# Front-phase hand-over to the recurrence: reordered Vector layernorm and residual work, and filler matmuls on TensorE

A Trainium2 kernel in raw Bass, reviewed for correctness before it was run.

## The reference

~~~python
import numpy as np
import jax
import jax.numpy as jnp
def _softmax(x, axis=-1):
    return jax.nn.softmax(x, axis=axis)
def _gelu(x):
    return jax.nn.gelu(x, approximate=True)
def _silu(x):
    return jax.nn.silu(x)
def _sigmoid(x):
    return jax.nn.sigmoid(x)
def _layernorm(x, axis=-1, eps=1e-05):
    m = jnp.mean(x, axis=axis, keepdims=True)
    v = jnp.var(x, axis=axis, keepdims=True)
    return (x - m) / jnp.sqrt(v + eps)
def _scatter_add(tgt, idx, src, axis=0):
    return tgt.at[idx].add(src)
def _segment_sum(src, seg, n):
    return jax.ops.segment_sum(src, seg, n)
kernel_name = 'mk_xattn_ffn_d2_seqx_r8_8b6f01'
def setup_inputs(seed: int=0):
    np.random.seed(seed)
    _w = jnp.asarray
    def _rec_inputs():
        import jax
        import jax.numpy as jnp
        _rk = jax.random.key(seed)
        x = -0.0003929 + 0.9999 * jax.random.normal(jax.random.fold_in(_rk, 1), (4, 256, 512), jnp.float32)
        _lenS = 256 - jax.random.randint(jax.random.fold_in(_rk, 7), (4,), 0, max(1, 256 // 4) + 1, jnp.int32)
        _lenS2 = 64 - jax.random.randint(jax.random.fold_in(_rk, 8), (4,), 0, max(1, 64 // 4) + 1, jnp.int32)
        _ctx_1024P = jax.random.normal(jax.random.fold_in(_rk, 11), (4, 16, 128), jnp.float32)
        _ctx_1024c = jax.random.dirichlet(jax.random.fold_in(_rk, 511), 0.3 * jnp.ones((16,), jnp.float32), (4, 64))
        _ctx_1024t = jnp.einsum('bsk,bkd->bsd', _ctx_1024c, _ctx_1024P)
        _ctx_1024t = _ctx_1024t * jax.lax.rsqrt(jnp.mean(jnp.square(_ctx_1024t)) + 1e-12) * 0.953939
        ctx_1024 = -1.39393e-06 + 0.999914 * (_ctx_1024t + 0.3 * jax.random.normal(jax.random.fold_in(_rk, 611), (4, 64, 128), jnp.float32))
        _validS = jnp.arange(256)[None, :] < _lenS[:, None]
        _validS2 = jnp.arange(64)[None, :] < _lenS2[:, None]
        _causal = jnp.tril(jnp.ones((256, 256), dtype=bool))
        mask_SxS2_ff0 = jnp.where(jnp.ones((256, 64), dtype=bool), 0.0, -1000000000.0).astype(jnp.float32)
        return (x, ctx_1024, _lenS2, mask_SxS2_ff0)
    x, ctx_1024, _lenS2, mask_SxS2_ff0 = _rec_inputs()
    def _L0_xattn_setup():
        import math
        import jax, jax.numpy as jnp
        import numpy as np
        N_HEADS = 32
        N_KV_HEADS = 8
        N_REP = N_HEADS // N_KV_HEADS
        HEAD_DIM = 512 // N_HEADS
        key = jax.random.key(seed)
        kq, kk, kv = jax.random.split(key, 3)
        B, S, T = (2, 256, 256)
        q = jax.random.normal(kq, (B, S, N_HEADS * HEAD_DIM), dtype=jnp.float32)
        k = jax.random.normal(kk, (B, T, N_KV_HEADS * HEAD_DIM), dtype=jnp.float32)
        v = jax.random.normal(kv, (B, T, N_KV_HEADS * HEAD_DIM), dtype=jnp.float32)
        mask = jnp.zeros((S, T), dtype=jnp.float32)
        return {'q': q, 'k': k, 'v': v, 'start_pos': 0, 'mask': mask}
    _L0_xattn_all = _L0_xattn_setup()
    _L0_xattn_in = {k: v for k, v in _L0_xattn_all.items() if k in ()}
    del _L0_xattn_all
    def _L0_ffn_setup():
        import jax, jax.numpy as jnp
        import numpy as np
        H = 512
        I = 1792
        G = 128
        def dequant(q, s, g=G):
            O, In = q.shape
            return (q.reshape(O, In // g, g).astype(s.dtype) * s[:, :, None]).reshape(O, In)
        key = jax.random.key(seed)
        ks = jax.random.split(key, 7)
        x = jax.random.normal(ks[0], (2, 256, H), dtype=jnp.float32)
        def mk_qlinear(kq, ksc, out_d, in_d):
            q = jax.random.randint(kq, (out_d, in_d), -8, 8, dtype=jnp.int32)
            s = jax.random.uniform(ksc, (out_d, in_d // G), dtype=jnp.float32, minval=0.005, maxval=0.02)
            return (q, s)
        gate_q, gate_s = mk_qlinear(ks[1], ks[2], I, H)
        up_q, up_s = mk_qlinear(ks[3], ks[4], I, H)
        down_q, down_s = mk_qlinear(ks[5], ks[6], H, I)
        return {'x': x, 'gate_q': gate_q, 'gate_s': gate_s, 'up_q': up_q, 'up_s': up_s, 'down_q': down_q, 'down_s': down_s}
    _L0_ffn_all = _L0_ffn_setup()
    _L0_ffn_in = {k: v for k, v in _L0_ffn_all.items() if k in ('gate_q', 'gate_s', 'up_q', 'up_s', 'down_q', 'down_s')}
    del _L0_ffn_all
    def _L1_xattn_setup():
        import jax, jax.numpy as jnp
        import numpy as np
        from jax import lax
        B, T, L, H, C = (32, 64, 128, 64, 512)
        A, FCH, K = (64, 10, 101)
        def _sig(z):
            return jnp.tanh(z * 0.5) * 0.5 + 0.5
        key = jax.random.key(seed)
        ks = jax.random.split(key, 20)
        sc = 0.02
        n = lambda k, sh: jax.random.normal(k, sh, dtype=jnp.float32) * sc
        inp = {'hbatch': jax.random.normal(ks[0], (B, T, 2 * H), dtype=jnp.float32), 'targets': jax.random.normal(ks[1], (B, L, C), dtype=jnp.float32), 'L_sy': n(ks[2], (H, H)), 'L_gy_w': n(ks[3], (H, 2 * H)), 'L_gy_b': jnp.zeros((H,), jnp.float32), 'L_yy_w': n(ks[4], (C, H)), 'L_yy_b': jnp.zeros((C,), jnp.float32), 'L_ys': n(ks[5], (4 * H, C)), 'L_ss': n(ks[6], (4 * H, H)), 'L_gs_w': n(ks[7], (4 * H, 2 * H)), 'L_gs_b': jnp.zeros((4 * H,), jnp.float32), 'Wa_s': n(ks[8], (A, H)), 'Wa_h': n(ks[9], (A, 2 * H)), 'ba': jnp.zeros((A,), jnp.float32), 'conv_w': n(ks[10], (FCH, 1, K)), 'Wa_f': n(ks[11], (A, FCH)), 'va': n(ks[12], (A,)), 'lengths': jax.random.randint(ks[13], (B,), T // 2, T + 1)}
        return inp
    _L1_xattn_all = _L1_xattn_setup()
    _L1_xattn_in = {k: v for k, v in _L1_xattn_all.items() if k in ('L_sy', 'L_gy_w', 'L_gy_b', 'L_yy_w', 'L_yy_b', 'L_ys', 'L_ss', 'L_gs_w', 'L_gs_b', 'Wa_s', 'Wa_h', 'ba', 'conv_w', 'Wa_f', 'va')}
    del _L1_xattn_all
    def _L1_ffn_setup():
        import jax, jax.numpy as jnp
        import numpy as np
        NUM_EXPERTS = 16
        TOP_K = 2
        INTER = 56
        key = jax.random.key(seed)
        k1, k2, k3, k4, k5 = jax.random.split(key, 5)
        B, S, H = (4, 256, 512)
        scale = 0.02
        return {'hid': jax.random.normal(k1, (B, S, H), dtype=jnp.float32), 'gate_w': jax.random.normal(k2, (NUM_EXPERTS, H), dtype=jnp.float32) * scale, 'u': jax.random.normal(k3, (NUM_EXPERTS * INTER, H), dtype=jnp.float32) * scale, 'g': jax.random.normal(k4, (NUM_EXPERTS * INTER, H), dtype=jnp.float32) * scale, 'd': jax.random.normal(k5, (H, NUM_EXPERTS * INTER), dtype=jnp.float32) * scale}
    _L1_ffn_all = _L1_ffn_setup()
    _L1_ffn_in = {k: v for k, v in _L1_ffn_all.items() if k in ('gate_w', 'u', 'g', 'd')}
    del _L1_ffn_all
    return {'x': x, 'ctx_1024': ctx_1024, '_lenS2': _lenS2, 'mask_SxS2_ff0': mask_SxS2_ff0, 'L0_ffn_gate_q': _L0_ffn_in['gate_q'], 'L0_ffn_gate_s': _L0_ffn_in['gate_s'], 'L0_ffn_up_q': _L0_ffn_in['up_q'], 'L0_ffn_up_s': _L0_ffn_in['up_s'], 'L0_ffn_down_q': _L0_ffn_in['down_q'], 'L0_ffn_down_s': _L0_ffn_in['down_s'], 'L1_xattn_L_sy': _L1_xattn_in['L_sy'], 'L1_xattn_L_gy_w': _L1_xattn_in['L_gy_w'], 'L1_xattn_L_gy_b': _L1_xattn_in['L_gy_b'], 'L1_xattn_L_yy_w': _L1_xattn_in['L_yy_w'], 'L1_xattn_L_yy_b': _L1_xattn_in['L_yy_b'], 'L1_xattn_L_ys': _L1_xattn_in['L_ys'], 'L1_xattn_L_ss': _L1_xattn_in['L_ss'], 'L1_xattn_L_gs_w': _L1_xattn_in['L_gs_w'], 'L1_xattn_L_gs_b': _L1_xattn_in['L_gs_b'], 'L1_xattn_Wa_s': _L1_xattn_in['Wa_s'], 'L1_xattn_Wa_h': _L1_xattn_in['Wa_h'], 'L1_xattn_ba': _L1_xattn_in['ba'], 'L1_xattn_conv_w': _L1_xattn_in['conv_w'], 'L1_xattn_Wa_f': _L1_xattn_in['Wa_f'], 'L1_xattn_va': _L1_xattn_in['va'], 'L1_ffn_gate_w': _L1_ffn_in['gate_w'], 'L1_ffn_u': _L1_ffn_in['u'], 'L1_ffn_g': _L1_ffn_in['g'], 'L1_ffn_d': _L1_ffn_in['d']}
def reference(x, ctx_1024, _lenS2, mask_SxS2_ff0, L0_ffn_gate_q, L0_ffn_gate_s, L0_ffn_up_q, L0_ffn_up_s, L0_ffn_down_q, L0_ffn_down_s, L1_xattn_L_sy, L1_xattn_L_gy_w, L1_xattn_L_gy_b, L1_xattn_L_yy_w, L1_xattn_L_yy_b, L1_xattn_L_ys, L1_xattn_L_ss, L1_xattn_L_gs_w, L1_xattn_L_gs_b, L1_xattn_Wa_s, L1_xattn_Wa_h, L1_xattn_ba, L1_xattn_conv_w, L1_xattn_Wa_f, L1_xattn_va, L1_ffn_gate_w, L1_ffn_u, L1_ffn_g, L1_ffn_d):
    import jax
    import jax.numpy as jnp
    def _L0_xattn_ref(q, k, v, start_pos, mask):
        import math
        import jax, jax.numpy as jnp
        import numpy as np
        N_HEADS = 32
        N_KV_HEADS = 8
        N_REP = N_HEADS // N_KV_HEADS
        HEAD_DIM = 512 // N_HEADS
        b, s, _ = q.shape
        t = k.shape[1]
        xq = q.reshape(b, s, N_KV_HEADS, N_REP, HEAD_DIM)
        xk = k.reshape(b, t, N_KV_HEADS, HEAD_DIM)
        xv = v.reshape(b, t, N_KV_HEADS, HEAD_DIM)
        scores = jnp.einsum('bsgrd,btgd->bgrst', xq, xk) / math.sqrt(HEAD_DIM)
        scores = scores + mask
        probs = jax.nn.softmax(scores.astype(jnp.float32), axis=-1).astype(q.dtype)
        out = jnp.einsum('bgrst,btgd->bsgrd', probs, xv)
        return out.reshape(b, s, N_HEADS * HEAD_DIM)
    def _L0_ffn_ref(x, gate_q, gate_s, up_q, up_s, down_q, down_s):
        import jax, jax.numpy as jnp
        import numpy as np
        H = 512
        I = 1792
        G = 128
        def dequant(q, s, g=G):
            O, In = q.shape
            return (q.reshape(O, In // g, g).astype(s.dtype) * s[:, :, None]).reshape(O, In)
        Wg = dequant(gate_q, gate_s)
        Wu = dequant(up_q, up_s)
        Wd = dequant(down_q, down_s)
        gate_score = jax.nn.silu(jnp.einsum('bsh,ih->bsi', x, Wg))
        intermediate = gate_score * jnp.einsum('bsh,ih->bsi', x, Wu)
        return jnp.einsum('bsi,hi->bsh', intermediate, Wd)
    def _L1_xattn_ref(hbatch, targets, L_sy, L_gy_w, L_gy_b, L_yy_w, L_yy_b, L_ys, L_ss, L_gs_w, L_gs_b, Wa_s, Wa_h, ba, conv_w, Wa_f, va, lengths):
        import jax, jax.numpy as jnp
        import numpy as np
        from jax import lax
        B, T, L, H, C = (32, 64, 128, 64, 512)
        A, FCH, K = (64, 10, 101)
        def _sig(z):
            return jnp.tanh(z * 0.5) * 0.5 + 0.5
        Bx, Tx, D = hbatch.shape
        mask = jnp.arange(Tx)[None, :] < lengths[:, None]
        enc_proj = jnp.einsum('btd,ad->bta', hbatch, Wa_h)
        def step(carry, tgt):
            s, c, alpha = carry
            f = lax.conv_general_dilated(alpha, conv_w, (1,), 'SAME', dimension_numbers=('NCH', 'OIH', 'NCH'))
            e = jnp.einsum('a,bta->bt', va, jnp.tanh(enc_proj + (s @ Wa_s.T)[:, None, :] + jnp.einsum('bft,af->bta', f, Wa_f) + ba))
            e = jnp.where(mask, e, jnp.float32(-1e+30))
            alpha_new = jax.nn.softmax(e, axis=1)[:, None, :]
            g = jnp.einsum('bt,btd->bd', alpha_new[:, 0], hbatch)
            y = jnp.tanh(g @ L_gy_w.T + L_gy_b + s @ L_sy.T) @ L_yy_w.T + L_yy_b
            rec = tgt @ L_ys.T + s @ L_ss.T + g @ L_gs_w.T + L_gs_b
            ig, fg, cg, og = jnp.split(rec, 4, axis=1)
            c_next = _sig(fg) * c + _sig(ig) * jnp.tanh(cg)
            s_next = _sig(og) * jnp.tanh(c_next)
            return ((s_next, c_next, alpha_new), y)
        init = (jnp.zeros((Bx, L_sy.shape[0]), hbatch.dtype), jnp.zeros((Bx, L_sy.shape[0]), hbatch.dtype), jnp.zeros((Bx, 1, Tx), hbatch.dtype))
        _, ys = lax.scan(step, init, jnp.swapaxes(targets, 0, 1))
        return jnp.swapaxes(ys, 0, 1)
    def _L1_ffn_ref(hid, gate_w, u, g, d):
        import jax, jax.numpy as jnp
        import numpy as np
        NUM_EXPERTS = 16
        TOP_K = 2
        INTER = 56
        B, S, H = hid.shape
        x = hid.reshape(-1, H)
        bs = x.shape[0]
        logits = x @ gate_w.T
        probs = jax.nn.softmax(logits.astype(jnp.float32), axis=-1)
        vals, idx = jax.lax.top_k(probs, TOP_K)
        vals = vals / jnp.sum(vals, axis=-1, keepdims=True)
        rows = jnp.arange(bs)[:, None]
        w = jnp.zeros((bs, NUM_EXPERTS), dtype=jnp.float32).at[rows, idx].set(vals)
        w = w.astype(x.dtype)
        gate_out = (x @ g.T).reshape(bs, NUM_EXPERTS, INTER)
        up_out = (x @ u.T).reshape(bs, NUM_EXPERTS, INTER)
        h = jax.nn.silu(gate_out) * up_out
        d_r = d.reshape(H, NUM_EXPERTS, INTER)
        out = jnp.einsum('bei,hei,be->bh', h, d_r, w)
        return out.reshape(B, S, H)
    x = x + _L0_xattn_ref(_layernorm(x, axis=-1), ctx_1024, ctx_1024, 0, mask_SxS2_ff0)
    x = x + _L0_ffn_ref(_layernorm(x, axis=-1), L0_ffn_gate_q, L0_ffn_gate_s, L0_ffn_up_q, L0_ffn_up_s, L0_ffn_down_q, L0_ffn_down_s)
    x = x + _L1_xattn_ref(ctx_1024, _layernorm(x, axis=-1), L1_xattn_L_sy, L1_xattn_L_gy_w, L1_xattn_L_gy_b, L1_xattn_L_yy_w, L1_xattn_L_yy_b, L1_xattn_L_ys, L1_xattn_L_ss, L1_xattn_L_gs_w, L1_xattn_L_gs_b, L1_xattn_Wa_s, L1_xattn_Wa_h, L1_xattn_ba, L1_xattn_conv_w, L1_xattn_Wa_f, L1_xattn_va, _lenS2)
    x = x + _L1_ffn_ref(_layernorm(x, axis=-1), L1_ffn_gate_w, L1_ffn_u, L1_ffn_g, L1_ffn_d)
    return x
_drawn_inputs = setup_inputs
def setup_inputs(seed=0):
    import zlib
    import numpy as np
    out = dict(_drawn_inputs(seed))
    spreads = {'mask_SxS2_ff0': (0.0, 0.474),
     'L1_xattn_L_gy_b': (0.0, 0.8),
     'L1_xattn_L_yy_b': (0.0, 0.292),
     'L1_xattn_L_gs_b': (0.0, 0.8),
     'L1_xattn_ba': (0.0, 0.8)}
    factors = {'L1_xattn_L_sy': 8.0,
     'L1_xattn_L_gy_w': 8.0,
     'L1_xattn_L_yy_w': 7.746,
     'L1_xattn_L_ys': 8.0,
     'L1_xattn_L_ss': 8.0,
     'L1_xattn_L_gs_w': 8.0,
     'L1_xattn_Wa_s': 8.0,
     'L1_xattn_Wa_h': 8.0,
     'L1_xattn_conv_w': 23.55,
     'L1_xattn_Wa_f': 8.0,
     'L1_xattn_va': 8.0,
     'L1_ffn_gate_w': 8.0,
     'L1_ffn_u': 8.0,
     'L1_ffn_g': 8.0,
     'L1_ffn_d': 8.0}
    for name, (base, spread) in spreads.items():
        noise = np.random.default_rng([zlib.crc32(name.encode()), seed]).standard_normal(out[name].shape)
        drawn = base * np.exp(spread * noise) if base else spread * noise
        out[name] = jnp.asarray(drawn.astype(out[name].dtype))
    for name, factor in factors.items():
        out[name] = (out[name] * factor).astype(out[name].dtype)
    return out
~~~

## The kernel before

This version passed the check below.

Parts that the change does not touch are left out, as marked.

~~~python
import math
from contextlib import ExitStack
import numpy as np
import concourse.bass as bass
from concourse import mybir
ALU = mybir.AluOpType
ACT = mybir.ActivationFunctionType
F32 = mybir.dt.float32
F16 = mybir.dt.float16
BF16 = mybir.dt.bfloat16
I32 = mybir.dt.int32
U32 = mybir.dt.uint32
AX = mybir.AxisListType
P = 128
B, S, H = 4, 256, 512
T, D = 64, 128
NQ = 4
QL = S // NQ
QC = B * QL
CL = S // 2
NE3 = 48
KT = H // P
HEADS, HD = 32, 16
I0, IT0 = 1792, 14
NE, EI = 16, 56
I1, IT1 = NE * EI, NE * EI // P
WSCALE = 256.0
J = 64
KW = 101
FCH = 10
TH = T // 2
NF = T
BIG = 1.0e30
EPS = 1e-5
def shape_constants():
# ... lines 36 to 54 left out
    fwd4 = np.tile(fwd.T, (B, 1))
# ... lines 56 to 59 left out
    return {
# ... lines 61 to 65 left out
        "c_iota": np.tile(np.arange(NE, dtype=f32), (P, 1)),
        "c_time": np.tile(np.arange(T, dtype=f32), (B, 1)),
        "c_time2": np.stack([np.tile(np.arange(TH), B), np.tile(np.arange(TH, T), B)]).astype(f32),
        "c_gatescale": np.stack([np.where(np.arange(P) < J, 1.0, 2.0), np.ones(P)], 1).astype(f32),
        "c_batchsel": (bm[None] == four).astype(f32),
        "c_half_batch": np.concatenate([np.repeat(np.eye(2), B, 1), np.tile(-2 * BIG * (np.arange(B)[None] != four), (1, 2))]).astype(f32),
    }
def build(nc, a, out):
    with ExitStack() as ctx:
        def sb(name, shape, dt=F32):
            return ctx.enter_context(nc.sbuf_tensor(name, shape, dt))
        def sem(name):
            return ctx.enter_context(nc.semaphore(name))
# ... lines 79 to 94 left out
        work = sb("work", [P, 4, 512])
        lys = sb("lys", [P, KT, 256])
        gbias = sb("gbias", [P, 2])
        gscale = sb("gscale", [P, 2])
# ... lines 99 to 123 left out
        hg = sb("hg", [P, 2, 256])
        hy = sb("hy", [P, 2, J])
        onesb = sb("onesb", [P, P], BF16)
        lens = sb("lens", [B, 1], I32)
        lens2 = sb("lens2", [2, B], I32)
        lensf = sb("lensf", [B, 1])
        lens2f = sb("lens2f", [2, B])
        time = sb("time", [B, T])
        time2 = sb("time2", [2, P])
        bsel_f = sb("bsel_f", [B, P])
        etl_f = sb("etl_f", [2 + B, P])
        etr_f = sb("etr_f", [2 + B, 8])
        bsel = sb("bsel", [B, P], BF16)
        maskb = sb("maskb", [B, T], BF16)
        etl = sb("etl", [2 + B, P], BF16)
        etr = sb("etr", [2 + B, 8], BF16)
        bgy = sb("bgy", [J, 1])
        nmx = sb("nmx", [P, 1])
        eh = sb("eh", [P, 8], F16)
        el = sb("el", [P, 8], F16)
        ex = sb("ex", [P, 2, 8])
        rinv = sb("rinv", [P, 2, B])
        g1 = sb("g1", [P, 8])
        gat = sb("gat", [P, 8])
        rs = sb("rs", [P, 8])
        ahn = sb("ahn", [P, 8])
        sh = sb("sh", [J, B], F16)
        sl = sb("sl", [J, B], F16)
        tfi = sb("tfi", [J, 8])
        xs = sb("xs", [J, 2, 12])
        ab = sb("ab", [J, 8])
        tc_sb = sb("tc_sb", [J, B])
        s2 = sb("s2", [J, 2, B])
        gwT = sb("gwT", [P, KT, NE])
        iota = sb("iota", [P, NE])
        tanh_sb, act_sb = work[:, 0:2, :], work[:, 2:4, :]
        otmp = hg[:].rearrange("p h g -> p (h g)")
        ctxT = ctx_lgs[:, 0:256].rearrange("p (h t) -> p h t", h=2)
        lgsT = ctx_lgs[:, 256:512]
        hg2 = ctx_lgs[:].bitcast(F16).rearrange("p (j h g) -> p j h g", j=2, h=2)
        ker = ker_mem[0:KW, :].rearrange("p (d r) -> p d r", d=3)
        qv = ker_mem[:, 0:256].rearrange("p (i b t) -> p i b t", i=2, b=B)
        th = enc[:]
        th_hi = ker_mem[:, 256:320].bitcast(F16)
        th_lo = ker_mem[:, 320:384].bitcast(F16)
        reuse = sscale[:].rearrange("p a b -> p (a b)")
        ahist = reuse[:, 0:S * 8].rearrange("p (l b) -> p l b", b=8)
        shist = reuse[0:J, S * 8:S * 12].rearrange("p (l b) -> p l b", b=B)
        uT = reuse[0:J + 1, S * 12:S * 12 + 2 * QC].rearrange("p (i n) -> p i n", i=2)
        def in_tiles(ap, k):
            return ap.rearrange("p (k o) -> p k o", k=k)
        HALF = IT0 * QC
        first, second = interT[:, 0:HALF], interT[:, HALF:2 * HALF]
        scores = [in_tiles(second[:, 0:2048], 4), rin[:].rearrange("p l b -> p (l b)").rearrange("p (g n) -> p g n", g=4)]
        pT = in_tiles(second[:, 2048:3072], 2)
        xT_pair = [in_tiles(first[:, 0:1024], KT), work[:, :, 256:512]]
        xT_rec = in_tiles(kbd[:, 1, :], KT)
        flat = work[:].rearrange("p a n -> p (a n)")
        scales = [sscale[:, 0, :], sscale[:, 1, :], flat[:, 0:I0], first[:, I0:2 * I0]]
        bank = [ctx.enter_context(nc.psum_tensor(f"bank{i}", [P, 512], F32)) for i in range(8)]
        nw = KT * I0
        words = wbig[:].bitcast(F16).rearrange("p (n two) -> p two n", two=2)
        wg, wu, wd = [[in_tiles(words[:, part, lo:hi], k) for part in (1, 0)]
                      for lo, hi, k in ((0, nw, KT), (nw, 2 * nw, KT), (2 * nw, 2 * nw + IT0 * H, IT0))]
        def parts_of(ap, k):
            both = ap.bitcast(F16)
            n = both.shape[1] // 2
            return [in_tiles(both[:, i * n:(i + 1) * n], k) for i in range(2)]
        x_flat = xT[:].rearrange("p k t -> p (k t)")
        x_part = [parts_of(x_flat[:, i * KT * QC:(i + 1) * KT * QC], KT) for i in range(2)]
        i_part = parts_of(first, IT0)
        m1 = KT * I1
        w1_places = ((0, m1, KT), (m1, 2 * m1, KT), (2 * m1, 3 * m1, IT1))
        w1g, w1u, w1d = [[in_tiles(words[:, part, lo:hi], k) for part in (1, 0)] for lo, hi, k in w1_places]
        expert = wbig[0:NE3, 3 * m1:3 * m1 + I1]
        expert_half = wbig[0:NE3, 3 * m1 + I1:3 * m1 + I1 + I1 // 2].bitcast(F16)
        x1_part = [parts_of(second[:, i * KT * QC:(i + 1) * KT * QC], KT) for i in range(2)] + x_part
        lyy = second[0:J + 1, 2048:2048 + H]
        place = [2048 + H]
# ... lines 203 to 218 left out
        def w1_piece(q):
            if q < 4 * KT:
                part, k, o0, o1 = q // (2 * KT), q // 2 % KT, q % 2 * (I1 // 2), (q % 2 + 1) * (I1 // 2)
            else:
                part, k, o0, o1 = 2, q - 4 * KT, 0, H
            parts = (w1g, w1u, w1d)[part]
            src = (a["g1T"], a["u1T"], a["d1T"])[part][k * P:(k + 1) * P, o0:o1]
            return src, tanh_sb[:, q % 2, 0:o1 - o0], parts[0][:, k, o0:o1], parts[1][:, k, o0:o1]
        PIECES = 4 * KT + IT1
        names = """vareps_ready mv_ready rstd_ready attn_in mask_in values_in rec_in setup_in w1_in expert_in fin_in out_done
            ln_ready tr_done xT_ready chain pchain achain
            score_done scaled max_ready exp_done pt_done pt_copied av_part attn_done
            product_ready high_ready low_ready xl_ready act_ready ih_ready gu_done w_done th_done inter_done down_done
            x_added y_added f_added rec_done rin_ready x1_low
            vbd_zero wsel_zero setup_v setup_mm setup_cp mask_ready scale_ready
            pre_done th_s th_full th_lo_ready eb_done et_done mx_ready eh_ready ex_ready el_ready sum_done ah_done hg_done rinv_ready ahn_ready
            prod_ready g_ready q0_ready q1_ready kept tg_ready ab_ready c_ready tc_ready s_ready sh_ready sl_ready sp_done
# ... lines 236 to 244 left out
        SETUP = 25
        DPART = [(0, 3), (3, 6), (6, 9), (9, 12), (12, 14)]
        LAST = 8 + len(DPART) - 1
        STEPS = 10
        TILES = NQ * IT0
# ... lines 250 to 277 left out
        G = (None, 1, 50, 96)
# ... lines 279 to 282 left out
        SPLIT = 134
        LAST_ADDED = (136, 143)
        E = (158, 195, 227)
# ... lines 286 to 290 left out
        GATES = (None, (38, 45), (101, 108), (155, 165))
        Y = (68, 128, 196, S)
        PRELUDE = (dict(outputs=0, tanh=2, rows=(4, 6), added=(6, 8), moments=(9, 11), rstd=(11, 13), normal=(13, 15), turn=(16, 18),
                        copy=(18, 20), low=(20, 22), router=22, routing=24, exp=24, top=25, turned=31, high=32, weights=33),
                   dict(outputs=0, tanh=2, rows=(4, 6), added=(6, 10), moments=(12, 14), rstd=(16, 18), normal=(18, 20), turn=(21, 23),
                        copy=(23, 25), low=(25, 27), router=55, routing=57, exp=57, top=58, turned=65, high=66, weights=67),
                   dict(outputs=0, tanh=2, rows=(4, 10), added=(6, 12), moments=(15, 16), rstd=(17, 18), normal=(18, 19), turn=(20, 21),
                        copy=(21, 22), low=(22, 24), router=23, routing=25, exp=25, top=26, turned=31, high=32, weights=32))
        def pace(q):
# ... lines 300 to 353 left out
        def _(sp):
# ... lines 355 to 431 left out
            for n in range(28, 32):
                load_keys(n)
            sp.dma_start(lys[:], a["LysT"].rearrange("(k p) o -> p k o", p=P)).then_inc(s["rec_in"], 16)
            sp.dma_start(gbias[:], a["gsb2"]).then_inc(s["rec_in"], 16)
            sp.dma_start(gscale[:], a["c_gatescale"]).then_inc(s["rec_in"], 16)
            small_loads = [(ctxT, a["ctxT"]), (wahT[:], a["WahT"]), (lgsT, a["LgsT"]), (lgyT[:], a["LgyT"]),
                           (lssT[:], a["LssT"]), (lsyT[:], a["LsyT"]), (convw[:], a["convw"]),
# ... lines 439 to 606 left out
        def _(dve):
            chain = [0]
            def link(ins):
                chain[0] += 1
                ins.then_inc(s["chain"], 1)
                dve.wait_ge(s["chain"], chain[0])
            def moments(n, slot):
                q = n % 2
                link(nc.vector.bn_stats(stats[:, q, :], x_sb[:, slot, :]))
                nc.vector.bn_aggr(mv[:, q, :], stats[:, q, :]).then_inc(s["mv_ready"], 1)
            def normalise(n, slot):
                q = n % 2
                if n >= 2:
                    dve.wait_ge(s["tr_done"], n - 1)
                dve.wait_ge(s["rstd_ready"], n + 1)
                nc.vector.tensor_scalar(xn[:, q, :], x_sb[:, slot, :], mv[:, q, 0:1], rstd[:, q, 0:1],
                                        ALU.subtract, ALU.mult).then_inc(s["ln_ready"], 1)
            def layernorm(n, slot):
                moments(n, slot)
                normalise(n, slot)
            def dequantise(n):
                product, integers, _, _ = weight_slice(n)
                dve.wait_ge(w_in[min(n, 8)], 16)
                dve.wait_ge(w_sc[scale_buffer(n)], 16 * (n // 4 + 1 if n < 8 else n // 2 - 1))
                nc.vector.scalar_tensor_tensor(product, integers, WSCALE, product, ALU.mult, ALU.mult).then_inc(s["product_ready"], 1)
            def low_part(n):
                product, _, high, low = weight_slice(n)
# ... lines 634 to 642 left out
            def attention(k):
# ... lines 644 to 646 left out
                for kt in range(KT):
# ... lines 648 to 655 left out
                    if kt == 1 and b < 2:
                        moments(6 * c + 2 + b, 4 * c + 1 + 2 * b)
                    dve.wait_ge(s["scaled"], n + 1)
                    if n >= KT:
                        dve.wait_ge(s["exp_done"], n - KT + 1)
                    nc.vector.tensor_reduce(smax[:, kt * 8:(kt + 1) * 8], v, AX.X, ALU.max, negate=True).then_inc(s["max_ready"], 1)
                    if kt == 2 and b < 2:
                        normalise(6 * c + 2 + b, 4 * c + 1 + 2 * b)
                    yield
                for g in range(4):
                    if k == B - 1 and g == 0:
                        moments(4, 0)
                    for n in slices_at(k, g, 0):
                        dequantise(n)
                    if k == B - 1 and g == 0:
                        normalise(4, 0)
                    if k == B - 1 and g == 2:
                        input_low(0, 0, bank[0])
# ... lines 674 to 677 left out
                for h in range(2):
# ... lines 679 to 681 left out
                    link(nc.vector.tensor_tensor(otmp[:, 256 * h:256 * h + 256].rearrange("p (h d) -> p h d", d=HD), o[:, :, 0:HD],
                                                 r.unsqueeze(2).broadcast_to([P, 16, HD]), ALU.mult))
                for half, slot in enumerate(rows_of(k)):
                    rows = slice(half * QL, (half + 1) * QL)
                    last = nc.vector.tensor_tensor(x_sb[rows, slot, :], x_sb[rows, slot, :], otmp[rows, :], ALU.add)
                last.then_inc(s["attn_done"], 1)
                dve.wait_ge(s["attn_done"], k + 1)
                yield
            def add_residual(slot, bk, ready, count, kind, scale=1.0):
                dve.wait_ge(ready, count)
                nc.vector.scalar_tensor_tensor(x_sb[:, slot, :], bk[:], scale, x_sb[:, slot, :], ALU.mult, ALU.add).then_inc(s[kind], 1)
                dve.wait_ge(s[kind], slot + 1)
            dve.wait_ge(x_in[0], 32)
            moments(0, 0)
            dve.wait_ge(x_in[1], 32)
            moments(1, 2)
            normalise(0, 0)
            normalise(1, 2)
            dve.wait_ge(x_in[2], 64)
            dve.wait_ge(s["mask_in"], 16 * 4)
            for _ in chunk_steps(0, attention):
                pass
            moments(5, 1)
            dve.wait_ge(x_in[3], 128)
            moments(6, 4)
            normalise(5, 1)
            normalise(6, 4)
            layernorm(7, 6)
            input_low(0, 1, bank[1])
            shadow = chunk_steps(1, attention)
            for it in range(IT0):
                for _ in range(2):
                    next(shadow)
                dve.wait_ge(s["th_done"], it + 1)
                i = it % 2
                if it >= 2:
                    dve.wait_ge(s["inter_done"], it - 1)
                link(nc.vector.scalar_tensor_tensor(act_sb[:, i, 0:QC], tanh_sb[:, i, 0:QC], 1.0, bank[2 + i][:, 0:QC], ALU.add, ALU.mult))
                nc.vector.scalar_tensor_tensor(act_sb[:, i, 0:QC], act_sb[:, i, 0:QC], 0.5 / WSCALE ** 2, bank[2 + i][:, QC:2 * QC],
                                               ALU.mult, ALU.mult).then_inc(s["act_ready"], 1)
            def masks():
                nc.vector.tensor_copy(lensf[:], lens[:])
                link(nc.vector.tensor_copy(lens2f[:], lens2[:]))
                nc.vector.tensor_scalar(maskb[:], time[:], lensf[:, 0:1], -BIG, ALU.is_ge, ALU.mult)
                link(nc.vector.tensor_tensor(time2[:].rearrange("p (b t) -> p b t", b=B), time2[:].rearrange("p (b t) -> p b t", b=B),
                                             lens2f[:].unsqueeze(2).broadcast_to([2, B, TH]), ALU.is_ge))
                link(nc.vector.tensor_scalar(etl_f[0:2, :], time2[:], -BIG, None, ALU.mult))
                nc.vector.tensor_copy(etl[:], etl_f[:])
                nc.vector.tensor_copy(etr[:], etr_f[:])
                nc.vector.tensor_copy(bsel[:], bsel_f[:]).then_inc(s["mask_ready"], 1)
            def in_halves(dst, src):
                link(nc.vector.tensor_copy(dst[:, 0], src))
                nc.vector.tensor_tensor(dst[:, 1], src, dst[:, 0], ALU.subtract).then_inc(s["part_ready"], 1)
            for _ in range(IT0 // 2):
                next(shadow)
            moments(10, 2)
            moments(11, 3)
            dve.wait_ge(s["setup_in"], 16 * SETUP)
            masks()
            normalise(10, 2)
            dve.wait_ge(s["scale_ready"], 1)
            in_halves(lss2[:], lssT[:])
            in_halves(was2[:], wasT[:])
            for _ in shadow:
                pass
            normalise(11, 3)
            dve.wait_ge(s["setup_v"], 1)
            in_halves(vae2[:], vae[:].rearrange("p h b -> p (h b)"))
            add_residual(0, bank[2], s["down_done"], 1, "x_added", 1 / WSCALE)
            input_low(1, 0, bank[0])
            layernorm(12, 0)
            input_low(1, 1, bank[1])
            dve.wait_ge(s["setup_cp"], 1)
            in_halves(enc2[:], enc[:])
            in_halves(hg2, hg[:])
            add_residual(1, bank[3], s["down_done"], 2, "x_added", 1 / WSCALE)
            layernorm(13, 1)
            halves = [slice(256 * half, 256 * half + 256) for half in range(2)]
            def residual(slot, bk, ready, count, scale, kind, t, apart=1):
                for half, cols in enumerate(halves):
                    yield from paced_half(t + half * (apart // 2), half * (apart % 2))
                    dve.wait_ge(ready, count)
                    last = nc.vector.scalar_tensor_tensor(x_sb[:, slot, cols], bk[:, cols], scale, x_sb[:, slot, cols], ALU.mult, ALU.add)
                    if half == 1:
                        last.then_inc(s[kind], 1)
                    yield True
            def gate_tile(q, it):
                n, t = q * IT0 + it, first_step(q, it)
                bk, act_i, tanh_i = tile_bank(n), act_sb[:, n % 2, 0:QC], tanh_sb[:, n % 2, 0:QC]
                yield from paced_half(t + 2, 1)
                dve.wait_ge(s["th_done"], n + 1)
                dve.wait_ge(s["inter_done"], n - 1)
                nc.vector.scalar_tensor_tensor(act_i, tanh_i, 1.0, bk[:, 0:QC], ALU.add, ALU.mult).then_inc(s["gated"], 1)
                yield True
                yield from paced_half(t + 3, 0)
                dve.wait_ge(s["gated"], n - IT0 + 1)
                nc.vector.scalar_tensor_tensor(act_i, act_i, 0.5 / WSCALE ** 2, bk[:, QC:2 * QC], ALU.mult, ALU.mult).then_inc(s["act_ready"], 1)
                yield True
            def expert_tile(q, it):
                n, t = TILES + q * IT1 + it, expert_step(q, it)
                bk, act_i, tanh_i = tile_bank(n), act_sb[:, n % 2, 0:QC], tanh_sb[:, n % 2, 0:QC]
                yield from paced_half(t + 2, 1)
                dve.wait_ge(s["th_done"], n + 1)
                dve.wait_ge(s["inter_done"], n - 1)
                nc.vector.scalar_tensor_tensor(act_i, tanh_i, 1.0, bk[:, 0:QC], ALU.add, ALU.mult).then_inc(s["gated"], 1)
                yield True
                yield from paced_half(t + 3, 0)
                dve.wait_ge(s["gated"], n - IT0 + 1)
                nc.vector.scalar_tensor_tensor(act_i, act_i, 0.5 / WSCALE ** 2, bk[:, QC:2 * QC], ALU.mult, ALU.mult).then_inc(s["upped"], 1)
                yield True
                yield from paced_half(t + 3, 1)
                dve.wait_ge(s["w_done"], n - TILES + 1)
                dve.wait_ge(s["upped"], n - TILES + 1)
                nc.vector.tensor_tensor(act_i, act_i, bank[6][:, 0:QC], ALU.mult).then_inc(s["act_ready"], 1)
                yield True
            def hidden_added(q, t):
                for p in range(2):
                    slot = 2 * q + p
                    yield from residual(slot, tile_bank(p), s["down_done"], slot + 1, 1 / WSCALE, "x_added", t[p], 2 if q == NQ - 1 else 1)
            def weight_pieces():
                for i in range(PIECES):
                    _, staged, high, low = w1_piece(i)
                    yield from paced_half(SPLIT + i, 1)
                    dve.wait_ge(s["split_high"], i + 1)
                    nc.vector.scalar_tensor_tensor(low, staged, WSCALE, high, ALU.mult, ALU.subtract).then_inc(s["split_done"], 1)
                    yield True
            def main_work():
# ... lines 809 to 814 left out
                for q in range(NQ - 1):
                    for it in range(IT1):
                        yield from expert_tile(q, it)
                    for p in range(2):
                        slot = 2 * q + p
                        yield from residual(slot, tile_bank(TILES + q * IT1 + IT1 - 2 + p), s["down_done"], 2 * NQ + slot + 1, 1 / WSCALE, "f_added",
                                            expert_down(q, p) + 4)
            stat = [0]
            def moments_at(n, slot, t, ready, count):
                i = n % 2
                yield from paced_half(t, 0)
                dve.wait_ge(ready, count)
                stat[0] += 1
                nc.vector.bn_stats(stats[:, i, :], x_sb[:, slot, :]).then_inc(s["stat_ready"], 1)
# ... lines 829 to 833 left out
            def normalise_at(n, slot, t):
                i = n % 2
                for half, cols in enumerate(halves):
                    yield from paced_half(t, half)
                    dve.wait_ge(s["tr_done"], n - 1)
# ... lines 839 to 843 left out
            def next_input(q):
# ... lines 845 to 849 left out
                for p in range(2):
                    for half, kts in enumerate((slice(0, 2), slice(2, 4))):
                        yield from paced_half(t + 10 + 2 * p, half)
                        input_low(q, p, bank[5 + p], kts, half == 1)
                        yield True
            def gates_input(q):
                for p in range(2):
                    t, slot = GATES[q][p], 2 * q + p
                    yield from moments_at(ln3(q, p), slot, t + 1, s["x_added"], slot + 1)
                    yield from normalise_at(ln3(q, p), slot, t + 4)
            def routing(q):
# ... lines 861 to 905 left out
            def prelude(q):
# ... lines 907 to 910 left out
                for p in range(2):
                    slot = 2 * q + p
                    yield from moments_at(ln4(q, p), slot, prelude_step(q, 'moments', p), s["y_added"], slot + 1)
                for p in range(2):
                    yield from normalise_at(ln4(q, p), 2 * q + p, prelude_step(q, 'normal', p))
# ... lines 916 to 989 left out
            for it in range(IT1):
# ... lines 991 to 994 left out
                link(nc.vector.scalar_tensor_tensor(act_i, tanh_i, 1.0, bk[:, 0:QC], ALU.add, ALU.mult))
                nc.vector.scalar_tensor_tensor(act_i, act_i, 0.5 / WSCALE ** 2, bk[:, QC:2 * QC], ALU.mult, ALU.mult).then_inc(s["upped"], 1)
                dve.wait_ge(s["upped"], n - TILES + 1)
                dve.wait_ge(s["w_done"], n - TILES + 1)
# ... lines 999 to 1002 left out
        def _(act):
# ... lines 1004 to 1048 left out
            def tanh_gate(n, bk):
                act.wait_ge(s["gu_done"], n + 1)
                if n >= 2:
                    act.wait_ge(s["act_ready"], n - 1)
                nc.scalar.activation(tanh_sb[:, n % 2, 0:QC], bk[:, 0:QC], ACT.Tanh, scale=0.5 / WSCALE).then_inc(s["th_done"], 1)
            for _ in chunk_steps(0, attention):
                pass
# ... lines 1056 to 1077 left out
            def setup(i):
                act.wait_ge(s["setup_mm"], i)
                if i == 1:
# ... lines 1081 to 1084 left out
                    act.wait_ge(s["attn_done"], 2 * B)
                    nc.scalar.activation(hg[:], bank[5][:].rearrange("p (h g) -> p h g", h=2), ACT.Copy).then_inc(s["setup_cp"], 1)
                else:
                    nc.scalar.activation(uh[:], bank[4][:, 0:256].rearrange("p (h g) -> p h g", h=2), ACT.Copy).then_inc(s["setup_cp"], 1)
            setup(1)
            copy_xT(1, 0, bank[0])
            copy_xT(1, 1, bank[1])
            setup(2)
            act.wait_ge(s["rec_in"], 48)
            for gp in range(2):
                last = nc.scalar.activation(gbias[:, gp:gp + 1], gbias[:, gp:gp + 1], ACT.Copy, scale=gscale[:, gp:gp + 1])
# ... lines 1096 to 1116 left out
            def main_work():
                for q in range(1, NQ):
                    for it in range(IT0):
                        n, t = q * IT0 + it, first_step(q, it)
                        yield from tanh_tile(n, t + 2)
                        if it == 0:
                            act.wait_ge(s["down_done"], 2 * q)
                        yield from high_tile(n, it, t + 3, 0)
                for i in range(PIECES):
                    _, staged, high, _ = w1_piece(i)
                    yield from paced_half(SPLIT + i, 0)
                    act.wait_ge(w1_staged[i % 2], 16 * (i // 2 + 1))
                    nc.scalar.activation(high, staged, ACT.Copy, scale=WSCALE).then_inc(s["split_high"], 1)
                    yield True
                for q in range(NQ - 1):
                    for it in range(IT1):
                        n, t = TILES + q * IT1 + it, expert_step(q, it)
                        yield from tanh_tile(n, t + 2)
                        if it == 0:
                            act.wait_ge(s["down_done"], 2 * NQ + 2 * q)
                        elif t - expert_step(q, it - 1) == 2:
                            yield from high_tile(n - 1, it - 1, t + 2, 1)
# ... lines 1139 to 1172 left out
            def prelude(q):
# ... lines 1174 to 1182 left out
                for p in range(2):
                    for i, (dst, src) in enumerate(prelude_copies(q, p)):
                        yield from paced_half(prelude_step(q, 'copy', p), 1 if q < 2 else i)
                        act.wait_ge(s["tr_done"], ln4(q, p) + 1)
# ... lines 1187 to 1260 left out
        def _(pe):
# ... lines 1262 to 1313 left out
            def setup(i):
# ... lines 1315 to 1323 left out
                else:
                    pe.wait_ge(s["setup_cp"], 1)
                    for hi in range(2):
                        for ho in range(2):
                            last = mm(bank[4][:, hi * P + ho * J:hi * P + ho * J + J], ker[:, hi - ho + 1, :], u_sb[:], start=True, stop=True)
                last.then_inc(s["setup_mm"], 1)
            def gates(slot, bk, signal):
                for gp in range(2):
                    for kt in range(KT):
                        last = mm(bk[:, gp * P:(gp + 1) * P], lys[:, kt, gp * P:(gp + 1) * P], xT_rec[:, kt, :], start=(kt == 0), stop=(kt == KT - 1))
                        if signal and gp == 1 and kt == KT - 1:
                            last.then_inc(s["rec_done"], 1)
                        yield True
            pe.wait_ge(s["attn_in"], 16)
            for _ in chunk_steps(0, attention):
                pass
            transposes(5, bank[1])
            pe.wait_ge(s["low_ready"], 8)
            pe.wait_ge(s["xl_ready"], 2)
            shadow = chunk_steps(1, attention)
            for it in range(IT0):
                if it >= 2:
                    pe.wait_ge(s["act_ready"], it - 1)
                for w, lo in ((wg, 0), (wu, QC)):
                    for kt in range(KT):
                        for wi, xi in ((0, 0), (1, 0), (0, 1)):
                            last = mm(bank[2 + it % 2][:, lo:lo + QC], w[wi][:, kt, it * P:(it + 1) * P], x_part[0][xi][:, kt, :],
                                      start=(kt == 0 and wi + xi == 0), stop=(kt == KT - 1 and xi == 1))
                        if kt == 2:
                            next(shadow)
                last.then_inc(s["gu_done"], 1)
            pe.wait_ge(s["act_ready"], IT0 - 1)
            def down_front(p):
                for it in range(IT0):
                    if p == 0 and (it == 0 or it >= IT0 - 3):
                        pe.wait_ge(s["inter_done"], max(it + 1, IT0 - 3))
                    if p == 0:
                        pe.wait_ge(s["low_ready"], next(n + 9 for n, (i0, i1) in enumerate(DPART) if i0 <= it < i1))
                    for ii, wi in ((0, 0), (0, 1), (1, 0)):
                        last = mm(bank[2 + p][:], i_part[ii][:, it, p * P:(p + 1) * P], wd[wi][:, it, :],
                                  start=(it == 0 and ii + wi == 0), stop=(it == IT0 - 1 and ii == 1))
                    if it % 2 == 1 - p and it < (14, 10)[p]:
                        next(shadow)
                    if p == 1 and it in (10, 12):
                        transposes(5 + it // 2, bank[it // 2 - 5])
                last.then_inc(s["down_done"], 1)
            def gates_front(p):
                pe.wait_ge(s["xl_ready"], 3 + p)
                transposes(ln3(0, p), bank[p])
                pe.wait_ge(s["xT_ready"], ln3(0, p) + 1)
                pe.wait_ge(s["rec_in"], 48)
                if p == 0:
                    pe.wait_ge(s["attn_done"], 2 * B)
                for _ in gates(p, bank[6 + p], True):
                    pass
            down_front(0)
            setup(1)
            down_front(1)
            assert next(shadow, None) is None
            setup(2)
            gates_front(0)
            gates_front(1)
            pe.wait_ge(s["xl_ready"], 4)
            pe.wait_ge(s["setup_cp"], 2)
            pe.wait_ge(s["setup_v"], 1)
            pe.wait_ge(s["mask_ready"], 1)
            pe.wait_ge(s["rin_ready"], 2)
            pe.wait_ge(s["part_ready"], 5)
            pe.wait_ge(s["identh_ready"], 1)
            def masks():
                mm(bank[1][:, 0:T], bsel[:], maskb[:], start=True, stop=False, skip_group_check=True)
                mm(bank[0][:, P:P + 8], etl[:], etr[:], start=False, stop=False, skip_group_check=True)
            def context_part():
                for j in range(2):
                    mm(bank[0][:, 0:P], identh[:], enc2[:, j, :], start=(j == 0), stop=False, skip_group_check=True)
            HALF_UNIT, UNIT = 1, 2
            def gate_up_tile(q, it):
                n, t = q * IT0 + it, first_step(q, it)
                unit = 0
                for w, lo in ((wg, 0), (wu, QC)):
                    for kt in range(KT):
                        for wi, xi in ((0, 0), (1, 0), (0, 1)):
                            yield from paced(t + unit // 12)
                            if unit == 0:
                                pe.wait_ge(s["act_ready"], n - 1)
                                if q > 1 and it < 2:
                                    pe.wait_ge(s["x_added"], 2 * q - 1 + it)
                                if it == 0:
                                    pe.wait_ge(s["xl_ready"], 2 * q + 2)
                            last = mm(tile_bank(n)[:, lo:lo + QC], w[wi][:, kt, it * P:(it + 1) * P], x_part[q % 2][xi][:, kt, :],
                                      start=(kt == 0 and wi + xi == 0), stop=(kt == KT - 1 and xi == 1))
                            unit += 1
                            if unit == 24:
                                last.then_inc(s["gu_done"], 1)
                            yield HALF_UNIT
            def down_rows(bk, p, tiles, w, done, t):
                unit = 0
                for it in range(tiles):
                    for ii, wi in ((0, 0), (0, 1), (1, 0)):
                        yield from paced(t + unit // 6)
                        if unit == 0:
                            pe.wait_ge(s["act_ready"], done - 1 + p)
# ... lines 1426 to 1430 left out
                        if unit == 3 * tiles:
                            last.then_inc(s["down_done"], 1)
                        yield UNIT
            def expert_tile(q, it):
                n, t = TILES + q * IT1 + it, expert_step(q, it)
                unit = 0
                for w, lo in ((w1g, 0), (w1u, QC)):
                    for kt in range(KT):
                        for wi, xi in ((0, 0), (1, 0), (0, 1)):
                            yield from paced(t + unit // 12)
                            if unit == 0:
                                pe.wait_ge(s["act_ready"], n - 1)
                                if it < 2:
                                    pe.wait_ge(s["x_added"] if q == 0 else s["f_added"], 2 * NQ if q == 0 else 2 * q - 1 + it)
                                if it == 0:
                                    pe.wait_ge(s["x1_low"], 2 * q + 2)
# ... lines 1447 to 1490 left out
            def gates_input(q):
                for p in range(2):
# ... lines 1493 to 1502 left out
                    yield from turn(ln3(q, p), bk, t + 7 + (q == 3 and p == 1), 2)
                    work = gates(slot, bk, True)
                    for unit in range(8):
                        yield from paced(t + 11 + p + unit // 2)
# ... lines 1507 to 1530 left out
            def prelude(q):
# ... lines 1532 to 1545 left out
                for p in range(2):
                    for part in range(4):
                        yield from paced(prelude_step(q, 'rows', p) + part // pace(q))
                        if part == 0:
                            pe.wait_ge(s["u_ready"], q + 1)
                            pe.wait_ge(s["w1_in"], 32)
                            if q == 2 and p == 1:
                                pe.wait_ge(s["y_added"], 2 * q + 1)
                        last = mm(rows_bank(q, p)[:, P * part:P * part + P], uT[:, q % 2, p * P:(p + 1) * P], lyy[:, P * part:P * part + P],
                                  start=True, stop=True)
                        if part == 3:
                            last.then_inc(s["yy_done"], 1)
                        yield HALF_UNIT
# ... lines 1559 to 1703 left out
            for p in range(2):
                for it in range(IT1):
                    if p == 0 and (it == 0 or it >= IT1 - 3):
                        pe.wait_ge(s["inter_done"], TILES + 3 * IT1 + max(it + 1, IT1 - 3))
                    for ii, wi in ((0, 0), (0, 1), (1, 0)):
                        last = mm(bank[6 + p][:], i_part[ii][:, it, p * P:(p + 1) * P], w1d[wi][:, it, :],
                                  start=(it == 0 and ii + wi == 0), stop=(it == IT1 - 1 and ii == 1))
                last.then_inc(s["down_done"], 1)
def kernel(**inputs):
    import concourse.bacc as bacc
# ... lines 1714 to 1741 left out
    aps = {k[2:]: nc.dram_tensor(k, v.shape, mybir.dt.from_np(v.dtype), kind="ExternalInput").ap() for k, v in arrays.items()}
    out = nc.dram_tensor("d_out", (B, S, H), F32, kind="ExternalOutput").ap()
# ... lines 1744 to 1747 left out
~~~

## The change

The change shortens the stretch between the first FFN quarter and the recurrence. On VectorE the residual and moments of rows 0 and 1 move ahead of the low-part splits, so that the rstd round trip overlaps other work, and the `enc2`/`hg2` splits move to the end. On TensorE, matmuls whose results nobody reads go into free bank 5 while the engine would wait, to keep its clock from dropping. They use the resident `onesb` as weights and the loaded `lys` bytes, viewed as bf16, as the moving operand.

~~~diff
--- before.py
+++ after.py
@@ -159,8 +159,9 @@
         tanh_sb, act_sb = work[:, 0:2, :], work[:, 2:4, :]
         otmp = hg[:].rearrange("p h g -> p (h g)")
         ctxT = ctx_lgs[:, 0:256].rearrange("p (h t) -> p h t", h=2)
         lgsT = ctx_lgs[:, 256:512]
+        lys_bf = lys[:].rearrange("p k o -> p (k o)").bitcast(BF16)
         hg2 = ctx_lgs[:].bitcast(F16).rearrange("p (j h g) -> p j h g", j=2, h=2)
         ker = ker_mem[0:KW, :].rearrange("p (d r) -> p d r", d=3)
         qv = ker_mem[:, 0:256].rearrange("p (i b t) -> p i b t", i=2, b=B)
         th = enc[:]
@@ -747,16 +748,18 @@
             normalise(11, 3)
             dve.wait_ge(s["setup_v"], 1)
             in_halves(vae2[:], vae[:].rearrange("p h b -> p (h b)"))
             add_residual(0, bank[2], s["down_done"], 1, "x_added", 1 / WSCALE)
+            moments(12, 0)
             input_low(1, 0, bank[0])
-            layernorm(12, 0)
+            normalise(12, 0)
+            add_residual(1, bank[3], s["down_done"], 2, "x_added", 1 / WSCALE)
+            moments(13, 1)
             input_low(1, 1, bank[1])
+            normalise(13, 1)
             dve.wait_ge(s["setup_cp"], 1)
             in_halves(enc2[:], enc[:])
             in_halves(hg2, hg[:])
-            add_residual(1, bank[3], s["down_done"], 2, "x_added", 1 / WSCALE)
-            layernorm(13, 1)
             halves = [slice(256 * half, 256 * half + 256) for half in range(2)]
             def residual(slot, bk, ready, count, scale, kind, t, apart=1):
                 for half, cols in enumerate(halves):
                     yield from paced_half(t + half * (apart // 2), half * (apart % 2))
@@ -1366,24 +1369,33 @@
                         next(shadow)
                     if p == 1 and it in (10, 12):
                         transposes(5 + it // 2, bank[it // 2 - 5])
                 last.then_inc(s["down_done"], 1)
+            def unread_front(count):
+                for _ in range(count):
+                    mm(bank[5][:], onesb[:], lys_bf[:, 0:512], start=True, stop=True)
             def gates_front(p):
                 pe.wait_ge(s["xl_ready"], 3 + p)
                 transposes(ln3(0, p), bank[p])
+                unread_front(3)
                 pe.wait_ge(s["xT_ready"], ln3(0, p) + 1)
                 pe.wait_ge(s["rec_in"], 48)
                 if p == 0:
                     pe.wait_ge(s["attn_done"], 2 * B)
-                for _ in gates(p, bank[6 + p], True):
-                    pass
+                for part, _ in enumerate(gates(p, bank[6 + p], True)):
+                    if part % 2 == 1:
+                        unread_front(1)
             down_front(0)
             setup(1)
             down_front(1)
             assert next(shadow, None) is None
             setup(2)
+            pe.wait_ge(s["setup_cp"], 1)
+            pe.wait_ge(s["rec_in"], 48)
+            unread_front(2)
             gates_front(0)
             gates_front(1)
+            unread_front(5)
             pe.wait_ge(s["xl_ready"], 4)
             pe.wait_ge(s["setup_cp"], 2)
             pe.wait_ge(s["setup_v"], 1)
             pe.wait_ge(s["mask_ready"], 1)
~~~

## The check

The check is the build for the chip, then a run in the instruction-level simulator with its race detector on. The run must end, and the outputs must be finite and agree with the reference within bounds. The ways it can end:

A. it passes
B. a data race: two accesses to the same memory (SBUF, PSUM or DRAM) that nothing orders, a PSUM bank conflict among them
C. a semaphore race: a wait that different increments can meet, or an increment or clear that is not ordered with a wait and can change what the wait sees
D. deadlock or hang: instructions wait on each other for ever, whether the build finds the cycle, the simulator stops, or the run times out
E. NaN or inf turns up in an output or on the way
F. wrong values: finite, but they differ from the reference by more than the check allows
G. a read of memory that was never written or still holds another tile's data, or an access out of bounds
H. the build refuses the kernel: no space, an operand or instruction that the hardware rules do not allow, or a check of the builder such as low-precision accumulation
I. the chip stops the program with an error

## The review, before the run

**Operand of the filler matmuls (least trusted).** `lys` is `sb("lys", [P, KT, 256])`, which defaults to F32. It is loaded from `a["LysT"]`, and `gates` reads it as fp32. The new view `lys_bf = lys[:].rearrange("p k o -> p (k o)").bitcast(BF16)` converts nothing.

`lys_bf[:, 0:512]` is therefore 256 fp32 words per partition, each giving two bf16 values. The high half is a truncated weight and harmless. The low half is the bottom 16 mantissa bits: one is read as a sign, eight as an exponent and seven as a mantissa.

`L_ys` is a normal draw times 0.02 times 8. The factor 8 is exact, and the product with 0.02 fills the low mantissa bits. The low bits are close to uniform, so the exponent field is all ones in about 1 of 256 low halves.

The slice holds 128 × 256 = 32768 low halves, so about 128 are NaN or inf. Others lie near 1e38 and can overflow in the sum. `onesb` sums all 128 partitions, so a low-half column stays free of these with probability about (255/256)^128 = 0.61. Roughly 100 columns of bank 5 become non-finite on every filler. The results are never read, but the instruction still yields NaN, and a simulator that demands finite results on the way stops at the first `unread_front(2)`.

**Bank 5 ordering.** `setup(1)` fills it, and ScalarE reads it in `activation(hg[:], bank[5]..., ACT.Copy).then_inc(s["setup_cp"], 1)`. TensorE now waits `setup_cp` ≥ 1 before the first filler. That closes write-after-read and the bank collision described in "PSUM — Partial Sum Buffer". Front transposes use banks 0 and 1, gates use 6 and 7, and `setup(2)` uses 4. Later visible users of bank 5 are fed by TensorE itself, in order, so stale NaN should be overwritten by `start=True` groups.

**`lys` ordering.** No visible code rewrites `lys`.

**`onesb` ordering.** Its initialisation is not shown. If it were covered only by `identh_ready`, which TensorE waits for later, the fillers would race with it. An early memset is more likely.

**VectorE reorder, counts.**
- `normalise(12)` needs `tr_done` ≥ 11, from transposes 10 inside `down_front(1)`. `normalise(13)` needs 12, from transposes 11. Both precede `gates_front`.
- `gates_front(0)` needs `xl_ready` 3, from `input_low(1, 0, ...)`, which still runs before the wait for `down_done` 2. `gates_front(1)` needs 4, from `input_low(1, 1, ...)`, which still runs before `normalise(13)`. No visible cycle.
- `down_done` 2 comes from `down_front(1)`, which does not depend on the moved lines.
- One remaining risk is a hidden ScalarE wait on `part_ready` before the rstd of row 13, since the last two splits now follow `normalise(13)`. None is visible.

**Slots.** `stats`, `mv`, `rstd` and `xn` alternate on `n % 2`. `moments(12, 0)` follows `normalise(10, 2)` and `moments(13, 1)` follows `normalise(11, 3)`, so no live slot is overwritten.

**Late splits.** `enc2` and `hg2` still wait `setup_cp` 1, `hg2` before overwriting `ctx_lgs`. TensorE still waits `part_ready` 5 before the recurrence.

**Bank 3 reuse.** `add_residual(1, ...)` precedes `ln_ready` 14, which transposes 13 need, so later tiles in bank 3 follow it.

**Build and accumulation.** 128×128 by 128×512 bf16 fills exactly one fp32 bank. Fillers between `gates` matmuls use another bank, so `start=True` cannot clear the gate groups' bits. Operand dtypes match.

**Output numerics.** The moved VectorE operations compute the same values, so a finite but wrong output is unlikely.

The decision rests on whether a non-finite, unread matmul result is tolerated. The presence of NaN patterns is close to certain.

Chances: A 36, B 6, C 1, D 4, E 47, F 2, G 2, H 1, I 1.

Forecast: E

## The result

The version produced NaN or inf.

~~~text
NonfiniteError: lys has 132 nan elements, 0.201416015625%
~~~

## The repair

A later version passed the same check. Against the failing version:

~~~diff
--- before.py
+++ after.py
@@ -154,19 +154,18 @@
         ab = sb("ab", [J, 8])
         tc_sb = sb("tc_sb", [J, B])
         s2 = sb("s2", [J, 2, B])
         gwT = sb("gwT", [P, KT, NE])
         iota = sb("iota", [P, NE])
         tanh_sb, act_sb = work[:, 0:2, :], work[:, 2:4, :]
         otmp = hg[:].rearrange("p h g -> p (h g)")
         ctxT = ctx_lgs[:, 0:256].rearrange("p (h t) -> p h t", h=2)
         lgsT = ctx_lgs[:, 256:512]
-        lys_bf = lys[:].rearrange("p k o -> p (k o)").bitcast(BF16)
         hg2 = ctx_lgs[:].bitcast(F16).rearrange("p (j h g) -> p j h g", j=2, h=2)
         ker = ker_mem[0:KW, :].rearrange("p (d r) -> p d r", d=3)
         qv = ker_mem[:, 0:256].rearrange("p (i b t) -> p i b t", i=2, b=B)
         th = enc[:]
         th_hi = ker_mem[:, 256:320].bitcast(F16)
         th_lo = ker_mem[:, 320:384].bitcast(F16)
         reuse = sscale[:].rearrange("p a b -> p (a b)")
         ahist = reuse[:, 0:S * 8].rearrange("p (l b) -> p l b", b=8)
         shist = reuse[0:J, S * 8:S * 12].rearrange("p (l b) -> p l b", b=B)
@@ -1366,19 +1365,19 @@
                         last = mm(bank[2 + p][:], i_part[ii][:, it, p * P:(p + 1) * P], wd[wi][:, it, :],
                                   start=(it == 0 and ii + wi == 0), stop=(it == IT0 - 1 and ii == 1))
                     if it % 2 == 1 - p and it < (14, 10)[p]:
                         next(shadow)
                     if p == 1 and it in (10, 12):
                         transposes(5 + it // 2, bank[it // 2 - 5])
                 last.then_inc(s["down_done"], 1)
             def unread_front(count):
                 for _ in range(count):
-                    mm(bank[5][:], onesb[:], lys_bf[:, 0:512], start=True, stop=True)
+                    mm(bank[5][:], wd[0][:, 0, 0:P], wd[0][:, 1, :], start=True, stop=True)
             def gates_front(p):
                 pe.wait_ge(s["xl_ready"], 3 + p)
                 transposes(ln3(0, p), bank[p])
                 unread_front(3)
                 pe.wait_ge(s["xT_ready"], ln3(0, p) + 1)
                 pe.wait_ge(s["rec_in"], 48)
                 if p == 0:
                     pe.wait_ge(s["attn_done"], 2 * B)
                 for part, _ in enumerate(gates(p, bank[6 + p], True)):
~~~

## Which parts matter

Each of these was run through the same check:

- only the part of the repair at lines 1375 to 1375 (from `mm(bank[5][:], onesb[:], lys_bf[:, 0:512], start=True, stop=True)`) of the failing version: passed the check

## Why

**The fault.** Two lines of the change make it together:

- `lys_bf = lys[:].rearrange("p k o -> p (k o)").bitcast(BF16)`
- `mm(bank[5][:], onesb[:], lys_bf[:, 0:512], start=True, stop=True)`

`lys` is declared `sb("lys", [P, KT, 256])`, so it is fp32, and its DMA loads the fp32 weights `a["LysT"]`. The bitcast converts nothing. It cuts each fp32 word into two bf16 patterns.

The high half is the weight with its mantissa cut short. It keeps the exponent of a finite weight and stays finite. The low half is the bottom 16 mantissa bits, read as one sign bit, eight exponent bits and seven mantissa bits.

`L_ys` is a normal draw times 0.02 times 8.0, so those bits are close to random. About 1 in 256 has an all-ones exponent, and of those all but 1 in 128 have a nonzero mantissa, which is NaN.

**The message.** `lys_bf[:, 0:512]` has 128 × 512 = 65536 elements. 132 / 65536 is 0.201416015625%, exactly the printed figure. The elements counted are therefore those of one filler's moving operand seen as bf16, under the tensor name `lys`.

Half of them, 32768, are low halves. The expected NaN count is 32768 / 256 × 127 / 128 = 127, and 132 lies well within chance of that.

The check objects to what the matmul reads. It does not name bank 5, where the result goes. A read of memory that was never written is another outcome of the check (G), so the NaN error speaks against a missing load. `pe.wait_ge(s["rec_in"], 48)` before the first filler agrees, since the three loads on `rec_in` give 48.

Every filler reads the same slice, so each would trip. The message does not name the instruction; in TensorE program order the first is in `unread_front(2)` after `setup(2)`.

**The repair.** One line cures it, and it passed the check alone: `mm(bank[5][:], wd[0][:, 0, 0:P], wd[0][:, 1, :], start=True, stop=True)`. Both operands are now one part of the down-projection weights in fp16. They are read in the format the real down-projection reads them in, and `down_front` has already multiplied with them earlier in TensorE order. Stationary width P and moving width H = 512 still fill one fp32 bank.

By the visible layout the later experts do not overwrite those words. `wd` starts at word 2 × 7168 = 14336 of `wbig`. The three expert parts end at 3 × 3584 = 10752, and `expert` and `expert_half` end at 12096.

This removes the non-finite operand itself, rather than hiding it from the check.

Deleting the definition of `lys_bf` has no effect on the result. The view has no other visible user, and the partial run kept the definition and passed.

The VectorE reorder, the waits on `setup_cp` and `rec_in` before the first filler, and the number and places of the fillers stayed as they were in the passing version. They are not part of the fault.

**Not settled.** Whether the check would also object to infinities, or to a non-finite result in bank 5 from finite operands, is not shown. Whether the fillers shorten the run is not shown either.

## On a chip

Probably only the checker objects: the code shown never reads the filler results, and the Trainium skill's page "PSUM — Partial Sum Buffer" says a matmul with `first_mm` overwrites the elements it writes, so NaN left in bank 5 should not survive where a later group's first matmul writes. This rests on the visible code and that page; some users of bank 5 are left out, and nothing shown says how TensorE treats NaN operands.

## The review in hindsight

The review named the cause and chose the right letter. The deciding step was to ask what the bitcast bytes are: "The low half is the bottom 16 mantissa bits", followed by the count "so about 128 are NaN or inf". The tool reported 132 NaN elements.

One detail was off. The review placed the objection in the result: "a simulator that demands finite results on the way stops at the first `unread_front(2)`". The message names `lys`, and its percentage fits the 65536 elements of the operand view, so the check fires on what the matmul reads. The estimate of roughly 100 non-finite columns in bank 5 was therefore not needed: the NaN patterns in the slice were enough.

The 36 left on a pass came from doubt whether an unread NaN is tolerated. That could not be settled from the code.

What the review said of the VectorE reorder and the bank 5 ordering held up, since the repair left both unchanged and passed. The `lys` and `onesb` orderings of the fillers were not tested by that pass, since the repaired fillers read neither tensor.

## What to carry to other kernels

When a matmul exists only to keep an engine busy, check the values of its operands as well as its bank and its waits: this simulator run stopped on NaN in an operand of a matmul whose result nobody reads. A bitcast from fp32 to a 16-bit float makes half the elements out of low mantissa bits, and for bf16 about 1 in 256 of those is NaN or inf when the low bits are close to random. Take filler operands from a tensor that already holds finite data in the format the matmul will read. A percentage in the message can be turned back into an element count, which can show which view was being read.
